# A change to a kernel

A Trainium2 kernel in raw Bass. Each change is traced through the code before it is run; then its result is given, and at the end why.

## The inputs

The reference program's inputs, by name, type and shape:

~~~text
L0_attn_hidden_states: float32 [16, 512, 256]
L0_attn_in_proj_w: float32 [1024, 256]
L0_attn_conv_w: float32 [512, 64, 4]
L0_attn_conv_b: float32 [512]
L0_attn_ln_g: float32 [512]
L0_attn_ln_b: float32 [512]
L0_attn_fc_w: float32 [256, 512]
L0_attn_fc_b: float32 [256]
L0_attn_cproj_w: float32 [512, 256]
L0_attn_cproj_b: float32 [512]
L0_attn_out_w: float32 [256, 512]
L0_ffn_wf: float32 [256, 256]
L0_ffn_uf: float32 [256, 256]
L0_ffn_bf: float32 [256]
L0_ffn_wi: float32 [256, 256]
L0_ffn_ui: float32 [256, 256]
L0_ffn_bi: float32 [256]
L0_ffn_wc: float32 [256, 256]
L0_ffn_uc: float32 [256, 256]
L0_ffn_bc: float32 [256]
L0_ffn_wo: float32 [256, 256]
L0_ffn_uo: float32 [256, 256]
L0_ffn_bo: float32 [256]
L0_ffn_in_c: float32 [256]
L0_c: float32 [16, 256]
L0_wmod: float32 [256, 1536]
L1_attn_w_qkv: float32 [256, 768]
L1_attn_w_out: float32 [256, 256]
L1_attn_head_scales: float32 [16]
L1_attn_head_dirs: float32 [16, 8]
L1_ffn_Wr: float32 [256, 8]
L1_ffn_br: float32 [8]
L1_ffn_W_up: float32 [4, 256, 682]
L1_ffn_b_up: float32 [4, 682]
L1_ffn_W_down: float32 [8, 682, 256]
L1_ffn_b_down: float32 [8, 256]
L1_c: float32 [16, 256]
L1_wmod: float32 [256, 1536]
~~~

## The kernel

This version passes the check below. Parts that the changes do not touch are left out, as marked.

~~~python
from contextlib import ExitStack
import numpy as np
import concourse.bass as bass
from concourse import mybir
F32 = mybir.dt.float32
F32R = mybir.dt.float32r
BF16 = mybir.dt.bfloat16
I32 = mybir.dt.int32
U32 = mybir.dt.uint32
ALU = mybir.AluOpType
ACT = mybir.ActivationFunctionType
AX = mybir.AxisListType
P = 128
NB = 16
T = 512
# ... lines 16 to 18 left out
NT = NB * TT
# ... lines 20 to 24 left out
SHIFT_A, SCALE_A, GATE_A, SHIFT_B, SCALE_B, GATE_B = 0, 2, 4, 6, 8, 10
class Signal:
    def __init__(self, ctx, nc, name, per=1, before=0):
        self.sem = ctx.enter_context(nc.semaphore(name))
        self.per, self.before = per, before
# ... lines 30 to 39 left out
        ps = outer.enter_context(nc.psum_tensor("psum", [P, 8, BANK], F32))
        mem = {
            "x": keep("x_residual", [P, NT, D]),
            "ident": keep("ident", [P, P]),
            "mod0": keep("mod0", [P, 12, NB]),
            "mod1": keep("mod1", [P, 12, NB]),
            "neg_half": keep("neg_half", [P, TT]),
# ... lines 47 to 60 left out
def modulation_stage(nc, t, ps, mem):
    with ExitStack() as ctx:
        def sb(name, shape, dt=F32):
            return ctx.enter_context(nc.sbuf_tensor(name, shape, dt))
# ... lines 65 to 76 left out
        def _(sp):
# ... lines 78 to 82 left out
            sp.dma_start(mem["ident"][:, :], t["ident"]).then_inc(ident_in, 16)
# ... lines 84 to 100 left out
        def _(dve):
            dve.memset(mem["neg_half"][:, :], -0.5).then_inc(consts, 1)
            dve.memset(mem["eps_col"][:, :], EPS).then_inc(consts, 1)
            for l in range(2):
# ... lines 105 to 108 left out
                for j in (SCALE_A, SCALE_B):
                    dve.tensor_scalar(table[:, j:j + 2, :], table[:, j:j + 2, :], 1.0, None, ALU.add).then_inc(raw, 1)
                for n, j in enumerate((GATE_A, GATE_B)):
                    gate = table[:, j:j + 2, :]
                    dve.tensor_scalar(sign[:, n], gate, 0.0, 2.0, ALU.is_ge, ALU.mult).then_inc(signed, 1)
                    dve.wait_ge(signed, 8 * l + 4 * n + 1)
                    dve.tensor_scalar(sign[:, n], sign[:, n], -1.0, None, ALU.add).then_inc(signed, 1)
# ... lines 116 to 121 left out
def mixer_weights(nc, t, ps, mem, w_in, w_conv, w_fc, w_out, w_comb, conv_b, neg_g, fc_bias, gate_bias, ones,
                  ones32, quads):
    with ExitStack() as ctx:
        def sb(name, shape, dt=F32):
            return ctx.enter_context(nc.sbuf_tensor("mw_" + name, shape, dt))
# ... lines 127 to 139 left out
        x_in, big, small = sem("x"), sem("big"), sem("small")
# ... lines 141 to 143 left out
        def _(sp):
# ... lines 145 to 152 left out
            sp.dma_start(f_in[:, :, :], t["in_wT"].rearrange("(k p) n -> p k n", p=P)).then_inc(big, 16)
            sp.dma_start(f_conv[:, :, :], t["conv_blocks"].rearrange("n p m -> p n m")).then_inc(big, 16)
# ... lines 155 to 157 left out
        def _(dve):
# ... lines 159 to 168 left out
            dve.tensor_tensor(fc_bias[:, :], ps[:, 3, 0:DK], fc_b[:, :], ALU.add).then_inc(comb, 1)
# ... lines 170 to 182 left out
        def _(act):
            for n, (f, w) in enumerate(((f_in, w_in), (f_conv, w_conv), (f_out, w_out), (f_fcg, w_fc),
                                        (f_comb, w_comb))):
                if n < 2:
                    act.wait_ge(big, 32)
# ... lines 188 to 210 left out
def mixer_stage(nc, t, ps, mem):
    x, ident, mod = mem["x"], mem["ident"], mem["mod0"]
    with ExitStack() as ctx:
        def sb(name, shape, dt=F32):
            return ctx.enter_context(nc.sbuf_tensor(name, shape, dt))
        def pair(name, shape):
            return sb(name + "_hi", shape, F32R), sb(name + "_lo", shape, F32R)
        def signal(name, per=1, before=0):
            return Signal(ctx, nc, "mx_" + name, per, before)
# ... lines 220 to 253 left out
        def bank(slot):
            return ps[:, slot % 8, :]
# ... lines 256 to 374 left out
        def dve_stats(dve, i):
# ... lines 376 to 383 left out
            dve.tensor_scalar(var_eps[:, :], moments[:, :, 1], EPS, None, ALU.add).then_inc(s_eps.sem, 1)
# ... lines 385 to 402 left out
        def dve_add(dve, i):
            for n in range(2):
                dve.wait_ge(*ot(i, n + 1))
                tiles = x[:, bass.ds(i * TT + 2 * n, 2), :]
                dve.tensor_tensor(tiles, tiles, bank(OUTT + n).rearrange("p (a d) -> p a d", a=2),
                                  ALU.add).then_inc(xs.sem, 1)
        def dve_body(dve, i, first, last_batch):
# ... lines 410 to 415 left out
            for m in range(IK):
# ... lines 417 to 421 left out
                dve.scalar_tensor_tensor(y[:, m, :], bank(CONV + m), conv_b[:, m:m + 1], gate[:, m, :],
                                         ALU.add, ALU.mult).then_inc(ys.sem, 1)
# ... lines 424 to 432 left out
            for m in range(DK):
# ... lines 434 to 437 left out
                dve.scalar_tensor_tensor(fc[:, m, :], mean[:, :], neg_g[:, m:m + 1], bank(FC + m),
                                         ALU.mult, ALU.add).then_inc(fc0.sem, 1)
# ... lines 440 to 466 left out
        def pool_rstd(pool, i):
            pool.wait_ge(*s_eps(i, 1))
            pool.tensor_tensor(rstd[:, :], var_eps[:, :], mem["neg_half"][:, :], ALU.pow).then_inc(s_pow.sem, 1)
# ... lines 470 to 482 left out
        def act_hT(act, i, first):
            for f in range(DK):
# ... lines 485 to 487 left out
                act.activation(hT[:, f, :], bank(LNT + f), ACT.Identity,
                               bias=mod[:, SHIFT_A + f, bass.ds(i, 1)],
                               scale=mod[:, SCALE_A + f, bass.ds(i, 1)]).then_inc(hTf.sem, 1)
# ... lines 491 to 499 left out
        def act_body(act, i, first, last_batch):
# ... lines 501 to 529 left out
            for m in range(DK):
                act.wait_ge(*op(i, m + 1))
                act.nop(nofuse=True)
                act.activation(delta[:, m, :], bank(OUT + m), ACT.Identity,
                               bias=gate_bias[:, m, bass.ds(i, 1)],
                               scale=mod[:, GATE_A + m, bass.ds(i, 1)]).then_inc(dl.sem, 1)
# ... lines 536 to 543 left out
def recurrent_stage(nc, t, ps, mem):
    x, ident, mod = mem["x"], mem["ident"], mem["mod0"]
    STEPS = NB
    with ExitStack() as ctx:
        def sb(name, shape, dt=F32):
            return ctx.enter_context(nc.sbuf_tensor("rc_" + name, shape, dt))
        def pair(name, shape):
            return sb(name + "_hi", shape, F32R), sb(name + "_lo", shape, F32R)
        def signal(name, per=1, before=0):
            return Signal(ctx, nc, "rc_" + name, per, before)
        out_x = sb("out_x", [P, DK, STEPS * T])
        out_c = sb("out_c", [P, DK, T])
        names = ("wf", "wi", "wc", "wo", "uf", "ui", "uc", "uo")
# ... lines 557 to 559 left out
        def signal(name, per=1, before=0):
            return Signal(ctx, nc, "rc_" + name, per, before)
        with ExitStack() as ctx_w:
# ... lines 563 to 565 left out
            small, hi, lo, start = (ctx_w.enter_context(nc.semaphore("rcw_" + n)) for n in ("small", "hi", "lo", "start"))
# ... lines 567 to 594 left out
        with ExitStack() as ctx:
# ... lines 596 to 615 left out
            def bank(slot):
                return ps[:, slot, :]
# ... lines 618 to 621 left out
            def pe_turn(pe, i, first):
# ... lines 623 to 625 left out
                for f in range(DK):
                    for n in range(TT):
                        last = pe.transpose(bank(SIDE + f)[:, n * P:(n + 1) * P], xn[:, n, f * P:(f + 1) * P],
                                            ident[:, :])
                last.then_inc(lnt.sem, 1)
            def pe_inputs(pe, i, first):
                pe.wait_ge(*hTl(i, DK))
                for m in range(DK):
                    for k in range(DK):
                        last = product3(pe, bank(SIDE + m), [v[:, k, m * P:(m + 1) * P] for v in w["wo"]],
# ... lines 636 to 670 left out
            def dve_layer_norm(dve, i, first):
# ... lines 672 to 674 left out
                for n in range(TT):
                    dve.wait_ge(*s_stat(i, n + 1))
                    dve.nop(nofuse=True)
                    dve.bn_aggr(moments[:, n, :], stats[:, n, :]).then_inc(s_mom.sem, 1)
                dve.wait_ge(*s_mom(i, TT))
                dve.tensor_scalar(var_eps[:, :], moments[:, :, 1], EPS, None, ALU.add).then_inc(s_eps.sem, 1)
# ... lines 681 to 697 left out
            def dve_step(dve, i, last_step):
                if not last_step:
                    dve_hT_lo(dve, i + 1)
                for m in range(DK):
# ... lines 702 to 706 left out
                    dve.tensor_tensor(c[:, m, :], gates[F][:, m, :], gates[I][:, m, :], ALU.add).then_inc(cu.sem, 1)
# ... lines 708 to 719 left out
            def pool_rstd(pool, i):
                pool.wait_ge(*s_eps(i, 1))
                pool.tensor_tensor(rstd[:, :], var_eps[:, :], mem["neg_half"][:, :], ALU.pow).then_inc(s_pow.sem, 1)
# ... lines 723 to 728 left out
            def _(pool):
                pool_rstd(pool, 0)
                pool_rstd(pool, 1)
                with pool.Fori(0, STEPS - 2) as i:
                    pool_new(pool, i)
                    pool_rstd(pool, i + 2)
                pool_new(pool, STEPS - 2)
                pool_new(pool, STEPS - 1)
            def act_hT(act, i):
                act.wait_ge(*lnt(i, 1))
                act.nop(nofuse=True)
                for f in range(DK):
                    act.activation(hT[:, f, :], bank(SIDE + f), ACT.Identity,
                                   bias=mod[:, SHIFT_B + f, bass.ds(i, 1)],
                                   scale=mod[:, SCALE_B + f, bass.ds(i, 1)]).then_inc(hTf.sem, 1)
# ... lines 744 to 746 left out
            def act_out(act, i):
                for m in range(DK):
                    act.wait_ge(*op(i, m + 1))
                    act.nop(nofuse=True)
# ... lines 751 to 780 left out
        with ExitStack() as ctx:
# ... lines 782 to 786 left out
            def _(pool):
                def step(i, u, first):
                    if not first:
                        pool.wait_ge(*th(i - 1, u + 1))
                    pool.tensor_tensor(z[u][:, :, :], out_x[:, :, bass.ds((2 * i + u) * T, T)], out_c[:, :, :],
                                       ALU.add).then_inc(zs.sem, 1)
                step(0, 0, True)
                step(0, 1, True)
                with pool.Fori(1, NB // 2) as i:
                    for u in range(2):
# ... lines 797 to 800 left out
                        pool.nop(nofuse=True)
                        pool.tensor_tensor(z[u][:, :, :], out_x[:, :, bass.ds((2 * i + u) * T, T)], out_c[:, :, :],
                                           ALU.add).then_inc(zs.sem, 1)
            @block.scalar
            def _(act):
                def step(i, u, first):
# ... lines 807 to 811 left out
                    act.nop(nofuse=True)
                    for m in range(DK):
                        last = act.activation(d[u][:, m, :], d[u][:, m, :], ACT.Copy,
                                              scale=mod[:, GATE_B + m, bass.ds(2 * i + u, 1)])
# ... lines 816 to 822 left out
            def _(pe):
                def step(i, u, first):
# ... lines 825 to 827 left out
                    for n in range(TT):
                        for f in range(DK):
                            last = pe.transpose(ps[:, 2 * u + n // 2, (n % 2) * D + f * P:(n % 2) * D + (f + 1) * P],
                                                d[u][:, f, n * P:(n + 1) * P], ident[:, :])
# ... lines 832 to 838 left out
            def _(dve):
                with dve.Fori(0, NB // 2) as i:
                    for u in range(2):
                        dve.wait_ge(*tu(i, u + 1))
                        tiles = x[:, bass.ds((2 * i + u) * TT, TT), :]
                        dve.tensor_tensor(tiles, tiles, ps[:, 2 * u:2 * u + 2, :].rearrange(
                            "p k (a d) -> p (k a) d", a=2), ALU.add).then_inc(ad.sem, 1)
# ... lines 846 to 848 left out
HEADS = 16
HD = 16
GROUP = 4
NG = HEADS // GROUP
AHEAD = 7
ATT_SCALE = HD ** -0.5
Q_PARTS = (0, 0, 0, 1, 1, 2)
K_PARTS = (0, 1, 2, 0, 1, 0)
LOADS = ((0, (0, 3), slice(0, 1)), (0, (3, 5), slice(1, 2)), (0, (5, 6), slice(2, 3)),
# ... lines 858 to 864 stand in the diff
        def sem(name):
            return ctx.enter_context(nc.semaphore("aw_" + name))
        f_qT, f_q = sb("qT", [P, DK, D]), sb("q", [P, DK, D])
# ... lines 868 to 874 stand in the diff
        def _(sp):
            sp.dma_start(dirs[:, :], t["head_dirs"]).then_inc(small, 16)
            sp.dma_start(scales[:, :], t["head_scales"]).then_inc(small, 16)
            sp.dma_start(f_qT[:, :, :], t["wqT"].rearrange("(k p) n -> p k n", p=P)).then_inc(small, 16)
            for n, f in enumerate((f_k, f_v)):
# ... lines 880 to 886 stand in the diff
            dve.tensor_scalar(sdirs[:, :], dirs[:, :], scales[:, 0:1], None, ALU.mult).then_inc(fold, 1)
            dve.wait_ge(prod, 1)
            dve.tensor_copy(form[:, :, :], ps[:, 0, :].rearrange("p (k n) -> p k n", k=DK)).then_inc(fold, 1)
            dve.wait_ge(fold, 2)
            for m in range(DK):
                d = form[:, m, m * P:(m + 1) * P]
                dve.scalar_tensor_tensor(d, mem["ident"][:, :], ATT_SCALE, d, ALU.mult, ALU.add).then_inc(fold, 1)
# ... lines 894 to 907 stand in the diff
                if n == 0:
                    act.wait_ge(fold, 5)
                if n == 1:
                    act.wait_ge(big, 64)
                act.activation(w[0][:, :, :], f[:, :, :], ACT.Copy).then_inc(hi, 1)
# ... lines 913 to 925 left out
def attention_stage(nc, t, ps, mem):
    x, ident, mod = mem["x"], mem["ident"], mem["mod1"]
    with ExitStack() as ctx:
        def sb(name, shape, dt=F32):
            return ctx.enter_context(nc.sbuf_tensor("at_" + name, shape, dt))
        def pair(name, shape):
            return sb(name + "_hi", shape, F32R), sb(name + "_lo", shape, F32R)
# ... lines 933 to 944 stand in the diff
        xn = sb("xn", [P, TT, D])
        hT = sb("hT", [P, DK, T])
        rest = hT
        hT_s = pair("hT", [P, DK, T])
        qk_parts = [sb(n, [P, 3, DK, T], BF16) for n in ("q_parts", "k_parts")]
        top = sb("top", [P, HEADS, TT])
        neg_top = sb("neg_top", [HEADS, 3, P], BF16)
        neg_rest = sb("neg_rest", [HEADS, P])
        oT = sb("oT", [P, T])
        recip = sb("recip", [P, TT, GROUP])
# ... lines 955 to 957 left out
        def bank(n):
            return ps[:, n, :]
        MAX0, SIDE_A, PV_BANK, SIDE_B = 3, 5, 6, 7
        MAX_TILES = (((3, 0),), ((2, 0), (0, 384)), ((1, 0),))
        def slot(h):
            return GROUP if h % (2 * GROUP) == GROUP else h % GROUP
        ST_PLACE = {0: (0, 0), 1: (1, 0), 3: (1, 384), 2: (2, 0)}
        P_COL = {0: 0, 1: 512, 3: 896, 2: 1024}
        const = signal("const")
        s_stat, s_mom, s_eps = signal("stat", TT), signal("moments", TT), signal("eps")
        s_pow, s_xn = signal("rstd"), signal("xn", TT)
        lnt, hTf, hTh, hTl = signal("ln_turned"), signal("hT_full", DK), signal("hT_hi", DK), signal("hT_lo", DK)
        vp, ve = signal("v_product", 2), signal("v_kept", 2)
        qp, q1, qr, q2, q3 = (signal(n, 4) for n in ("qk_product", "qk_part1", "qk_rest", "qk_part2", "qk_part3"))
        stored = signal("stored", 16 * N_STORES)
# ... lines 973 to 979 stand in the diff
        block = ctx.enter_context(nc.Block())
        def pe_max(pe, b, h, f):
            if h % GROUP == 0 and f == 0:
                pe.wait_ge(*loaded[h // GROUP](b, loaded[0].per))
            n = 3 * h + f
            if n >= 2:
                pe.wait_ge(*mxr(b, 4 * ((n - 2) // 3) + (1, 3, 4)[(n - 2) % 3]))
            elif not (isinstance(b, int) and b == 0):
                pe.wait_ge(*mxr(b - 1, 4 * HEADS - 1 + n))
# ... lines 989 to 998 stand in the diff
                pe.wait_ge(*row[h // GROUP](b, 48))
            if h:
                pe.wait_ge(*ex(b, 3 * (h - 1) + f + 1))
            elif not first:
                pe.wait_ge(*ex(b - 1, 3 * (HEADS - 1) + f + 1))
# ... lines 1004 to 1016 stand in the diff
                    pe.wait_ge(*oe(b - 1, NG))
            else:
                pe.wait_ge(*oe(b, g))
            for kt in range(TT):
                for hh in range(GROUP):
                    w = T - kt * P
                    last = pe.matmul(bank(PV_BANK)[32 * hh:32 * hh + 32, kt * P:T], values[:, kt, GROUP * g + hh, :],
                                     probs[:, slot(GROUP * g + hh), P_COL[kt]:P_COL[kt] + w], start=(kt == 0), stop=(kt == TT - 1),
                                     tile_position=(0, 32 * hh), skip_group_check=True)
            last.then_inc(pv.sem, 1)
        def pe_values(pe, b):
            for n in range(2):
                for a in range(2):
                    for k in range(DK):
                        tile = slice((2 * n + a) * P, (2 * n + a + 1) * P)
                        last = product3(pe, bank((SIDE_A, SIDE_B)[n])[:, a * D:(a + 1) * D],
                                        [h[:, k, tile] for h in hT_s], [w[:, k, :] for w in wv], k == 0, k == DK - 1)
                last.then_inc(vp.sem, 1)
        def pe_turn_ln(pe, b):
            pe.wait_ge(*s_xn(b, TT))
            for f in range(DK):
                for n in range(TT):
                    last = pe.transpose(bank((SIDE_A, SIDE_B)[f])[:, n * P:(n + 1) * P], xn[:, n, f * P:(f + 1) * P],
                                        ident[:, :])
            last.then_inc(lnt.sem, 1)
        def pe_qk(pe, n):
            w, m = (wq, wk)[n // 2], n % 2
# ... lines 1044 to 1047 left out
        def pe_turn_max(pe, b, g):
            pe.wait_ge(*mxr(b, 4 * GROUP * (g + 1)))
            pe.transpose(bank(PV_BANK)[0:HEADS, 0:P], top[:, GROUP * g:GROUP * (g + 1), :].rearrange("p h q -> p (h q)"),
                         ident[:, :]).then_inc(mtp.sem, 1)
        def pe_turn_o(pe, b, g, side):
            pe.wait_ge(*oe(b, g + 1))
            for n in range(TT):
                last = pe.transpose(bank(side)[:, n * P:(n + 1) * P], oT[:, n * P:(n + 1) * P], ident[:, :])
            last.then_inc(otp.sem, 1)
        def pe_turn_tok(pe, b, f):
            pe.wait_ge(*on(b, NG))
            for n in range(TT):
                last = pe.transpose(bank((SIDE_A, SIDE_B)[f])[:, n * P:(n + 1) * P], o_tok[:, n, f * P:(f + 1) * P],
                                    ident[:, :])
            last.then_inc(yp.sem, 1)
        def pe_out(pe, b, m):
            pe.wait_ge(*yl(b, DK))
            for k in range(DK):
                last = product3(pe, bank((SIDE_A, SIDE_B)[m]), [v[:, k, m * P:(m + 1) * P] for v in wo],
                                [h[:, k, :] for h in o_s], k == 0, k == DK - 1)
            last.then_inc(wp.sem, 1)
        def pe_turn_delta(pe, b, n):
            pe.wait_ge(*dl(b, DK))
            for a in range(2):
                for f in range(DK):
                    tile = slice((2 * n + a) * P, (2 * n + a + 1) * P)
                    last = pe.transpose(bank(SIDE_B)[:, a * D + f * P:a * D + (f + 1) * P], delta[:, f, tile], ident[:, :])
            last.then_inc(hp.sem, 1)
        def pe_batch(pe, i, first, last):
            for h in range(HEADS):
                for f in range(3):
                    if f == 2 and h % GROUP == 0 and not (first and h == 0):
                        pe.wait_ge(*neg(i, 4 * (h // GROUP + 1)))
                        pe_pv(pe, *((i, h // GROUP - 1) if h else (i - 1, NG - 1)))
                    pe_scores(pe, i, h, f, first)
                    if h + AHEAD < HEADS:
                        pe_max(pe, i, h + AHEAD, f)
                    elif not last:
                        pe_max(pe, i + 1, h + AHEAD - HEADS, f)
                if h % GROUP == 1 and not (last and h + GROUP > HEADS):
                    g = h // GROUP
# ... lines 1089 to 1138 left out
        def _(pe):
# ... lines 1140 to 1150 left out
            pe.wait_ge(const.sem, 3)
# ... lines 1152 to 1167 left out
        def dve_stats(dve, b):
# ... lines 1169 to 1171 left out
            for n in range(TT):
                dve.wait_ge(*s_stat(b, n + 1))
                dve.nop(nofuse=True)
                dve.bn_aggr(moments[:, n, :], stats[:, n, :]).then_inc(s_mom.sem, 1)
            dve.wait_ge(*s_mom(b, TT))
            dve.tensor_scalar(var_eps[:, :], moments[:, :, 1], EPS, None, ALU.add).then_inc(s_eps.sem, 1)
        def dve_norm(dve, b, first=False):
# ... lines 1179 to 1183 left out
                dve.tensor_scalar(xn[:, n, :], tile, moments[:, n, 0:1], rstd[:, n:n + 1],
                                  ALU.subtract, ALU.mult).then_inc(s_xn.sem, 1)
        def dve_max(dve, b, h, fills=(0, 1, 2)):
            for f in fills:
                tiles, n = MAX_TILES[f], 3 * h + f
# ... lines 1189 to 1196 stand in the diff
                dve.tensor_tensor(hT_s[1][:, f, :], hT[:, f, :], hT_s[0][:, f, :].bitcast(F32),
                                  ALU.subtract).then_inc(hTl.sem, 1)
        def dve_neg_max(dve, b, g, first=False):
            src, k = bank(PV_BANK)[0:HEADS, 0:P], 4 * g
# ... lines 1201 to 1211 left out
        def dve_normal(dve, b, g, side):
            src = bank(side).rearrange("p (q h c) -> p q h c", q=TT, h=GROUP)
# ... lines 1214 to 1218 left out
            out = o_tok[:, :, g * GROUP * HD:(g + 1) * GROUP * HD].rearrange("p q (h c) -> p q h c", h=GROUP)
            dve.tensor_tensor(out, src[:, :, :, 0:HD], recip[:, :, :].unsqueeze(3).to_broadcast([P, TT, GROUP, HD]),
# ... lines 1221 to 1234 left out
        def dve_add(dve, b, n):
            dve.wait_ge(*hp(b, n + 1))
            tiles = x[:, bass.ds(b * TT + 2 * n, 2), :]
            dve.tensor_tensor(tiles, tiles, bank(SIDE_B).rearrange("p (a d) -> p a d", a=2), ALU.add).then_inc(xs.sem, 1)
        def dve_batch(dve, i, first, last, norm):
            for h in range(HEADS):
# ... lines 1241 to 1244 left out
                elif h + AHEAD < HEADS:
                    dve_max(dve, i, h + AHEAD)
                elif not last:
                    dve_max(dve, i + 1, h + AHEAD - HEADS)
                if h % GROUP == 1 and not (last and h + GROUP > HEADS):
                    g = h // GROUP
# ... lines 1251 to 1266 left out
                if h == 8 and norm:
                    dve_stats(dve, i + 2)
                if h == 11 and norm:
# ... lines 1270 to 1273 left out
        def _(dve):
# ... lines 1275 to 1281 left out
            dve.memset(k_stack[STACK:STACK + 3, :, :], 1.0).then_inc(const.sem, 1)
            dve.memset(values[:, :, :, HD:HD + 1], 1.0).then_inc(const.sem, 1)
            dve.memset(values[:, :, :, HD + 1:], 0.0).then_inc(const.sem, 1)
# ... lines 1285 to 1298 left out
        def act_exp(act, b, h, first):
            g = h // GROUP - (1 if h % GROUP == 0 else 0)
# ... lines 1301 to 1304 left out
            for f, w in enumerate((512, 512, 256)):
                act.wait_ge(*stp(b, 3 * h + f + 1))
                act.activation(probs[:, slot(h), 512 * f:512 * f + w], bank(f)[:, 0:w], ACT.Exp).then_inc(ex.sem, 1)
# ... lines 1308 to 1312 left out
        def act_values(act, b):
            for n in range(2):
                act.wait_ge(*vp(b, n + 1))
                act.activation(values[:, 2 * n:2 * n + 2, :, 0:HD].rearrange("p a h c -> p a h c"),
                               bank((SIDE_A, SIDE_B)[n]).rearrange("p (a h c) -> p a h c", a=2, h=HEADS),
                               ACT.Copy).then_inc(ve.sem, 1)
        def act_hT(act, b):
# ... lines 1320 to 1322 left out
            act.nop(nofuse=True)
            for f in range(DK):
                act.activation(hT[:, f, :], bank((SIDE_A, SIDE_B)[f]), ACT.Identity,
                               bias=mod[:, SHIFT_A + f, bass.ds(b, 1)],
                               scale=mod[:, SCALE_A + f, bass.ds(b, 1)]).then_inc(hTf.sem, 1)
# ... lines 1328 to 1342 left out
        def act_delta(act, b, m):
            act.wait_ge(*wp(b, m + 1))
            act.nop(nofuse=True)
            act.activation(delta[:, m, :], bank((SIDE_A, SIDE_B)[m]), ACT.Copy,
                           scale=mod[:, GATE_A + m, bass.ds(b, 1)]).then_inc(dl.sem, 1)
        def act_batch(act, i, first, last):
            for h in range(HEADS):
                act_exp(act, i, h, first)
                if h % GROUP == 0 and not (first and h == 0):
                    act_keep_oT(act, *((i, h // GROUP - 1) if h else (i - 1, NG - 1)))
# ... lines 1353 to 1377 left out
            b = NB - 1
            act_keep_oT(act, b, NG - 1)
            act_o_hi(act, b)
            for m in range(DK):
                act_delta(act, b, m)
# ... lines 1383 to 1390 stand in the diff
        @block.gpsimd
        def _(pool):
# ... lines 1393 to 1402 stand in the diff
            sp.wait_ge(*q3(b, 2 * side + 2))
            for j in range(3):
                for m in range(2):
                    sp.dma_start(parts_dram[side, j, :, 8 * m:8 * m + 8, :].rearrange("c h t -> h c t"),
                                 qk_parts[side][:, j, m, :]).then_inc(stored.sem, 16)
        def sp_load(sp, b, g):
            if not (isinstance(b, int) and b == 0):
                sp.wait_ge(*stp(b - 1, 3 * GROUP * (g + 1)))
            if g == 0:
                sp.wait_ge(*stored(b, stored.per))
            for side, n, parts in LOADS:
                src = parts_dram[side, parts, :, GROUP * g:GROUP * (g + 1), :]
                if src.shape[0] == 1 and n[1] - n[0] > 1:
                    src = src.to_broadcast([n[1] - n[0], HD, GROUP, T])
                sp.dma_start((q_stack, k_stack)[side][n[0] * HD:n[1] * HD, GROUP * g:GROUP * (g + 1), :], src
                             ).then_inc(loaded[g].sem, 16)
        def sp_row(sp, b, g):
            sp.wait_ge(*neg(b, 4 * (g + 1)))
            for j in range(3):
                sp.dma_start(q_stack[STACK + j:STACK + j + 1, GROUP * g:GROUP * (g + 1), :].rearrange(
# ... lines 1423 to 1458 left out
def router_stage(nc, t, ps, mem, rows_dram, logits):
    x, ident, mod = mem["x"], mem["ident"], mem["mod1"]
    with ExitStack() as ctx:
        def sb(name, shape, dt=F32):
            return ctx.enter_context(nc.sbuf_tensor("ro_" + name, shape, dt))
        def signal(name, per=1, before=0):
            return Signal(ctx, nc, "ro_" + name, per, before)
# ... lines 1466 to 1497 left out
        def _(pe):
            def turn(b, u, first):
# ... lines 1500 to 1503 left out
                for f in range(DK):
                    for n in range(TT):
                        last = pe.transpose(ps[:, 4 * u + f, n * P:(n + 1) * P], xn[u][:, n, f * P:(f + 1) * P], ident[:, :])
                last.then_inc(lnt.sem, 1)
            def route(b, u, first):
# ... lines 1509 to 1521 left out
                for n in range(TT):
                    for f in range(DK):
                        last = pe.transpose(ps[:, 4 * u + 2 + n // 2, (n % 2) * D + f * P:(n % 2) * D + (f + 1) * P],
                                            hT[u][:, f, n * P:(n + 1) * P], ident[:, :])
# ... lines 1526 to 1542 left out
        def _(dve):
            def statistics(b, u):
# ... lines 1545 to 1547 left out
                for n in range(TT):
                    dve.wait_ge(*s_stat(b, n + 1))
                    dve.nop(nofuse=True)
                    dve.bn_aggr(moments[u][:, n, :], stats[u][:, n, :]).then_inc(s_mom.sem, 1)
                dve.wait_ge(*s_mom(b, TT))
                dve.tensor_scalar(var_eps[u][:, :], moments[u][:, :, 1], EPS, None, ALU.add).then_inc(s_eps.sem, 1)
            def norm(b, u, first):
# ... lines 1555 to 1561 left out
            def keep_logits(b, u):
                dve.wait_ge(*lgp(b, 1))
                dve.tensor_tensor(logits[:, bass.ds(b * TT, TT), :],
                                  ps[:, 4 * u, 0:TT * EXPERTS].rearrange("p (n e) -> p n e", e=EXPERTS),
                                  b_r[:, :].unsqueeze(1).to_broadcast([P, TT, EXPERTS]), ALU.add).then_inc(lgs.sem, 1)
# ... lines 1567 to 1569 left out
            norm(0, 0, True)
            dve.wait_ge(*s_xn(0, TT))
            statistics(2, 0)
            norm(1, 1, True)
            with dve.Fori(0, NB // 2 - 2) as i:
                for u in range(2):
# ... lines 1576 to 1578 left out
                    norm(b + 2, u, False)
# ... lines 1580 to 1583 left out
            for u in range(2):
                norm(b + 2 + u, u, False)
# ... lines 1586 to 1590 left out
        def _(pool):
            def steps(b, u, first):
# ... lines 1593 to 1597 left out
                pool.nop(nofuse=True)
                for f in range(DK):
                    last = pool.tensor_tensor(diag[u][:, f, :], ident[:, :],
# ... lines 1601 to 1609 left out
        def _(act):
            def modulate(b, u, first):
# ... lines 1612 to 1614 left out
                act.nop(nofuse=True)
                for f in range(DK):
                    last = act.activation(hT[u][:, f, :], ps[:, 4 * u + f, :], ACT.Identity,
                                          bias=mod[:, SHIFT_B + f, bass.ds(b, 1)],
                                          scale=mod[:, SCALE_B + f, bass.ds(b, 1)])
# ... lines 1620 to 1641 left out
def choose_stage(nc, t, ps, mem, rows_dram, logits, index, staging, out):
    ident = mem["ident"]
    with ExitStack() as ctx:
        def sb(name, shape, dt=F32):
            return ctx.enter_context(nc.sbuf_tensor("ch_" + name, shape, dt))
        def sem(name):
            return ctx.enter_context(nc.semaphore("ch_" + name))
        top, total = sb("top", [P, NT]), sb("total", [P, NT])
# ... lines 1650 to 1655 left out
        same, before = sb("same", [P, P]), sb("before", [P, P])
# ... lines 1657 to 1675 left out
        consts, s, e1, turned, cnt, counted, made, took, done = (sem(n) for n in (
            "consts", "steps", "exp", "turned", "count", "counted", "made", "took", "done"))
# ... lines 1678 to 1707 left out
        def _(dve):
# ... lines 1709 to 1713 left out
            then(dve.tensor_reduce(top[:, :], logits[:, :, :], AX.X, ALU.max))
            then(dve.tensor_tensor(prob[:, :, :], logits[:, :, :], top[:, :].unsqueeze(2).to_broadcast([P, NT, EXPERTS]),
# ... lines 1716 to 1733 left out
            base = n[0]
            with dve.Fori(0, ROUNDS) as i:
                dve.wait_ge(s, i * 3 + base)
# ... lines 1737 to 1741 left out
                for c in range(3):
                    dve.tensor_scalar(hit[c][:, :], val[:, :], cand[:, c:c + 1].bitcast(F32), 0.0, ALU.is_ge, ALU.add,
                                      accum_out=count[:, c:c + 1]).then_inc(cnt, 1)
                dve.wait_ge(counted, i + 1)
                dve.tensor_scalar(reached[:, :], ps[:, 1, 0:3], float(CAP), 0.0, ALU.is_ge, ALU.add,
                                  accum_out=n_reached[:, :]).then_inc(s, 1)
                dve.wait_ge(s, i * 3 + (base + 1))
                dve.tensor_scalar(step[:, :], n_reached[:, :], units[:, bass.ds(i, 1)], None, ALU.mult).then_inc(s, 1)
                dve.wait_ge(s, i * 3 + (base + 2))
# ... lines 1751 to 1753 left out
            then(dve.tensor_scalar(above[:, :], val[:, :], thr[:, :].bitcast(F32), 0.0, ALU.is_gt, ALU.add,
                                   accum_out=counts[:, 0:1]))
            then(dve.tensor_scalar(equal[:, :], val[:, :], thr[:, :].bitcast(F32), 0.0, ALU.is_equal, ALU.add,
                                   accum_out=counts[:, 1:2]))
# ... lines 1758 to 1804 left out
        def _(pe):
# ... lines 1806 to 1824 left out
            def add_up(c, first, final):
                for j in range(TT):
                    pe.wait_ge(m_sems[j], c + 1)
                    for e in range(EXPERTS):
                        w = 2 * SLOTS
                        rhs = facts[:, j, bass.ds(c, 1), e, :, :].rearrange("p c v a -> p (c v a)")
                        last = pe.matmul(ps[:, 6, e * w:(e + 1) * w], match[j][:, e, :], rhs,
                                         start=(first and j == 0 and e == 0), stop=(final and j == TT - 1),
                                         skip_group_check=True)
# ... lines 1834 to 1847 left out
def expert_stage(nc, t, ps, mem, rows_dram, index, staging, out):
    rows_out = out.rearrange("b t d -> (b t) d")
    ident = mem["ident"]
    PER_LOOP = PER_GROUP * CHUNKS
    with ExitStack() as ctx:
        def sb(name, shape, dt=F32):
            return ctx.enter_context(nc.sbuf_tensor("ex_" + name, shape, dt))
        def pair(name, shape):
            return sb(name + "_hi", shape, F32R), sb(name + "_lo", shape, F32R)
        def signal(name, per=1, before=0):
            return Signal(ctx, nc, "ex_" + name, per, before)
# ... lines 1859 to 1882 left out
        def _(pool):
# ... lines 1884 to 1893 left out
            def scatter(n, e, c):
# ... lines 1895 to 1898 left out
                for a in range(TT):
                    pool.indirect_dma_start(
                        out=rows_out, out_offset=bass.IndirectOffsetOnAxis(
                            ap=index[:, e, c * TT + a:c * TT + a + 1], axis=0),
                        in_=result[n % 2][:, a, :], in_offset=None, compute_op=ALU.add).then_inc(scat.sem, 16)
# ... lines 1904 to 1969 left out
        def _(dve):
# ... lines 1971 to 1983 left out
            def group(g, first, final):
                for m in range(PER_LOOP):
# ... lines 1986 to 1999 left out
                    for a in range(TT):
# ... lines 2001 to 2004 left out
                        dve.tensor_tensor(summed[:, a, :], ps[:, 6 + a // 2, (a % 2) * D:(a % 2 + 1) * D],
                                          b_down[:, bass.ds(g * PER_GROUP + m // CHUNKS, 1), :].rearrange(
                                              "p e d -> p (e d)"), ALU.add).then_inc(sm.sem, 1)
# ... lines 2008 to 2093 left out
def _layout(i):
    c = np.ascontiguousarray
    def col(name):
# ... lines 2097 to 2111 left out
    later = np.triu(np.ones((P, P), bool), 1)
    masks = np.where(np.stack([later, later.T]), np.float32(-3.0e38), np.float32(0.0))
# ... lines 2114 to 2120 left out
    before = same & (row < col_no)
# ... lines 2122 to 2135 left out
        "before": before.astype(np.float32), "iota": np.tile(np.arange(P, dtype=np.float32), (P, 1)),
# ... lines 2137 to 2152 left out
~~~

## The check

Each version is built for the chip and then run in the instruction-level simulator with its race detector on. The run must end, and the outputs must be finite and agree with the reference within bounds. A version can fail by a data race, a semaphore race, a deadlock, NaN or inf, wrong values, a read of memory that it has not written, or a refusal by the build. The simulator fills memory that was never written with NaN and refuses most reads of bytes that still belong to an earlier tile.

## Change 1, to the kernel above

~~~diff
--- before.py
+++ after.py
@@ -858,7 +858,8 @@
          (1, (0, 3), slice(0, 3)), (1, (3, 5), slice(0, 2)), (1, (5, 6), slice(0, 1)))
 N_STORES = 2 * 3 * 2
 STACK = len(Q_PARTS) * HD
-def attention_weights(nc, t, ps, mem, wq, wk, wv, wo, ident_b, mask_q, mask_k):
+LOWEST = -3.0e38
+def attention_weights(nc, t, ps, mem, wq, wk, wv, wo, later):
     with ExitStack() as ctx:
         def sb(name, shape, dt=F32):
             return ctx.enter_context(nc.sbuf_tensor("aw_" + name, shape, dt))
@@ -868,7 +869,6 @@
         f_k, f_v, f_o = sb("k", [P, DK, D]), sb("v", [P, DK, D]), sb("o", [P, DK, D])
         dirs, sdirs, scales = sb("dirs", [HEADS, D]), sb("sdirs", [HEADS, D]), sb("scales", [HEADS, 1])
         form = sb("form", [P, DK, D])
-        masks = sb("masks", [P, 2, P])
         small, big, fold, prod, hi, lo, const = (sem(n) for n in ("small", "big", "fold", "prod", "hi", "lo", "const"))
         block = ctx.enter_context(nc.Block())
         @block.sync
@@ -880,7 +880,7 @@
                 sp.dma_start(f[:, :, :], t["w_qkv"][:, (n + 1) * D:(n + 2) * D].rearrange(
                     "(k p) n -> p k n", p=P)).then_inc(big, 16)
             sp.dma_start(f_o[:, :, :], t["w_out1"].rearrange("(k p) n -> p k n", p=P)).then_inc(big, 16)
-            sp.dma_start(masks[:, :, :], t["masks"].rearrange("n p m -> p n m")).then_inc(big, 16)
+            sp.dma_start(later[:, T - P:T], t["masks"][0]).then_inc(big, 16)
         @block.vector
         def _(dve):
             dve.wait_ge(small, 48)
@@ -894,14 +894,12 @@
             dve.wait_ge(prod, 2)
             dve.tensor_copy(f_q[:, :, :], ps[:, 1, :].rearrange("p (k n) -> p k n", k=DK)).then_inc(fold, 1)
             dve.wait_ge(big, 64)
-            dve.tensor_copy(ident_b[:, :], mem["ident"][:, :]).then_inc(const, 1)
-            dve.tensor_copy(mask_q[:, :], masks[:, 0, :]).then_inc(const, 1)
-            dve.tensor_copy(mask_k[:, :], masks[:, 1, :]).then_inc(const, 1)
+            dve.memset(later[:, 0:T - P], 0.0).then_inc(const, 1)
             for n, (f, w) in enumerate(((f_q, wq), (f_k, wk), (f_v, wv), (f_o, wo))):
                 dve.wait_ge(hi, n + 1)
                 dve.tensor_tensor(w[1][:, :, :], f[:, :, :], w[0][:, :, :].bitcast(F32), ALU.subtract).then_inc(lo, 1)
             dve.wait_ge(lo, 4)
-            dve.wait_ge(const, 3)
+            dve.wait_ge(const, 1)
         @block.scalar
         def _(act):
             for n, (f, w) in enumerate(((f_q, wq), (f_k, wk), (f_v, wv), (f_o, wo))):
@@ -933,12 +931,12 @@
         def signal(name, per=1, before=0):
             return Signal(ctx, nc, "at_" + name, per, before)
         wq, wk, wv, wo = (pair(n, [P, DK, D]) for n in ("wq", "wk", "wv", "wo"))
-        ident_b, mask_q, mask_k = (sb(n, [P, P], BF16) for n in ("ident_b", "mask_q", "mask_k"))
-        attention_weights(nc, t, ps, mem, wq, wk, wv, wo, ident_b, mask_q, mask_k)
+        later = sb("later", [P, T])
+        attention_weights(nc, t, ps, mem, wq, wk, wv, wo, later)
         parts_dram = nc.dram_tensor("qk_parts", (2, 3, HD, HEADS, T), BF16, kind="Internal").ap()
         q_stack = sb("q_stack", [P, HEADS, T], BF16)
         k_stack = sb("k_stack", [P, HEADS, T], BF16)
-        probs = sb("probs", [P, GROUP + 1, 1280])
+        probs = sb("probs", [P, GROUP + 1, 3 * T])
         values = sb("values", [P, TT, HEADS, 32])
         stats, moments = sb("stats", [P, TT, 6]), sb("moments", [P, TT, 2])
         var_eps, rstd = sb("var_eps", [P, TT]), sb("rstd", [P, TT])
@@ -973,7 +971,7 @@
         loaded = [signal(f"loaded{g}", 16 * len(LOADS)) for g in range(NG)]
         mxp, mxr = signal("max_scores", 3 * HEADS), signal("max", 4 * HEADS)
         mtp, neg, row = signal("max_turned", NG), signal("neg_max", 4 * NG), [signal(f"max_row{g}", 48) for g in range(NG)]
-        stp, ex = signal("scores", 3 * HEADS), signal("exp", 3 * HEADS)
+        stp, ex, cut = signal("scores", 3 * HEADS), signal("exp", 3 * HEADS), signal("exp_causal", HEADS)
         pv, oe, otp, rc, on = (signal(n, NG) for n in ("pv", "oT_kept", "oT_turned", "recip", "o_normal"))
         yp, yh, yl = signal("o_turned", DK), signal("o_hi", DK), signal("o_lo", DK)
         wp, dl, hp, xs = signal("out_product", DK), signal("delta", DK), signal("delta_turned", 2), signal("x_added", 2)
@@ -989,10 +987,8 @@
             for qt, col in MAX_TILES[f]:
                 w = (qt + 1) * P
                 out = bank(MAX0 + n % 2)[:, col:col + w]
-                pe.matmul(out, q_stack[0:STACK, h, qt * P:(qt + 1) * P], k_stack[0:STACK, h, 0:w],
-                          start=True, stop=True)
-                last = pe.matmul(bank(MAX0 + n % 2)[:, col + w - P:col + w], ident_b[:, :], mask_q[:, :],
-                                 start=False, stop=True, skip_group_check=True)
+                last = pe.matmul(out, q_stack[0:STACK, h, qt * P:(qt + 1) * P], k_stack[0:STACK, h, 0:w],
+                                 start=True, stop=True)
             last.then_inc(mxp.sem, 1)
         def pe_scores(pe, b, h, f, first):
             if h % GROUP == 0 and f == 0:
@@ -1004,13 +1000,11 @@
             for kt in ((0,), (1, 3), (2,))[f]:
                 bk, col = ST_PLACE[kt]
                 w = T - kt * P
-                pe.matmul(bank(bk)[:, col:col + w], k_stack[0:STACK + 3, h, kt * P:(kt + 1) * P],
-                          q_stack[0:STACK + 3, h, kt * P:T], start=True, stop=True)
-                last = pe.matmul(bank(bk)[:, col:col + P], ident_b[:, :], mask_k[:, :],
-                                 start=False, stop=True, skip_group_check=True)
+                last = pe.matmul(bank(bk)[:, col:col + w], k_stack[0:STACK + 3, h, kt * P:(kt + 1) * P],
+                                 q_stack[0:STACK + 3, h, kt * P:T], start=True, stop=True)
             last.then_inc(stp.sem, 1)
         def pe_pv(pe, b, g):
-            pe.wait_ge(*ex(b, 3 * GROUP * (g + 1)))
+            pe.wait_ge(*cut(b, GROUP * (g + 1)))
             if g == 0:
                 pe.wait_ge(*ve(b, 2))
                 if not (isinstance(b, int) and b == 0):
@@ -1189,8 +1183,11 @@
                 dve.wait_ge(*mxp(b, n + 1))
                 for qt, col in tiles:
                     w = (qt + 1) * P
-                    dve.tensor_reduce(top[:, h, qt:qt + 1], bank(MAX0 + n % 2)[:, col:col + w], AX.X,
-                                      ALU.max).then_inc(mxr.sem, 1)
+                    dve.nop(nofuse=True)
+                    scores = bank(MAX0 + n % 2)[:, col:col + w]
+                    dve.tensor_tensor_reduce(out=scores, in0=scores, in1=later[:, T - w:T], scale=1.0, scalar=LOWEST,
+                                             op0=ALU.add, op1=ALU.max,
+                                             accum_out=top[:, h, qt:qt + 1]).then_inc(mxr.sem, 1)
         def dve_hT_lo(dve, b):
             for f in range(DK):
                 dve.wait_ge(*hTh(b, f + 1))
@@ -1383,8 +1380,17 @@
         def pool_rstd(pool, b):
             pool.wait_ge(*s_eps(b, 1))
             pool.tensor_tensor(rstd[:, :], var_eps[:, :], mem["neg_half"][:, :], ALU.pow).then_inc(s_pow.sem, 1)
-        def pool_qk3(pool, b):
-            for n in range(4):
+        def pool_cut(pool, b, h):
+            pool.wait_ge(*ex(b, 3 * h + 3))
+            pool.nop(nofuse=True)
+            first = probs[:, slot(h), :].rearrange("p (f c) -> p f c", c=T)[:, :, 0:P]
+            pool.affine_select(first, first, pattern=[[0, 3], [1, P]], compare_op=ALU.is_ge, fill=0.0, base=0,
+                               channel_multiplier=-1)
+            fourth = probs[:, slot(h), P_COL[3]:P_COL[3] + P]
+            pool.affine_select(fourth, fourth, pattern=[[1, P]], compare_op=ALU.is_ge, fill=0.0, base=0,
+                               channel_multiplier=-1).then_inc(cut.sem, 1)
+        def pool_qk3(pool, b, pieces=range(4)):
+            for n in pieces:
                 pool.wait_ge(*q2(b, n + 1))
                 pool.tensor_tensor(qk_parts[n // 2][:, 2, n % 2, :], rest[:, n % 2, :], qk_parts[n // 2][:, 1, n % 2, :],
                                    ALU.subtract).then_inc(q3.sem, 1)
@@ -1393,10 +1399,17 @@
             pool_rstd(pool, 0)
             pool_rstd(pool, 1)
             pool_qk3(pool, 0)
+            def pool_batch(pool, i, last, norm):
+                for h in range(HEADS):
+                    pool_cut(pool, i, h)
+                    if h in (3, 4) and not last:
+                        pool_qk3(pool, i + 1, (2 * (h - 3), 2 * (h - 3) + 1))
+                    if h == 9 and norm:
+                        pool_rstd(pool, i + 2)
             with pool.Fori(0, NB - 2) as i:
-                pool_qk3(pool, i + 1)
-                pool_rstd(pool, i + 2)
-            pool_qk3(pool, NB - 1)
+                pool_batch(pool, i, False, True)
+            pool_batch(pool, NB - 2, False, False)
+            pool_batch(pool, NB - 1, True, False)
         def sp_store(sp, b, side):
             if side == 0 and not (isinstance(b, int) and b == 0):
                 sp.wait_ge(*loaded[NG - 1](b - 1, loaded[0].per))
~~~

### Trace

1. Hunks in order.
   - `attention_weights` takes `later` instead of `ident_b, mask_q, mask_k`, and `LOWEST` is added.
   - The `masks` staging buffer goes. A DMA fills `later[:, 384:512]` from `t["masks"][0]`.
   - Three DVE copies become one memset of `later[:, 0:384]`, and the `const` wait goes from 3 to 1.
   - `later` is [P, 512] F32, and `probs` grows from 1280 to 1536 columns per slot.
   - A signal `cut` (HEADS per batch) is added.
   - `pe_max` and `pe_scores` lose their mask matmuls.
   - `pe_pv` waits on `cut` instead of `ex`.
   - `dve_max` uses `tensor_tensor_reduce` in place in PSUM.
   - Pool gains `pool_cut`, and `pool_qk3` and `pool_rstd` are interleaved among the cuts.

2. Is `later` written before its first read? The `big` DMAs are f_k, f_v, f_o and the new one: 4 × 16 = 64, so `wait_ge(big, 64)` still counts exactly. The memset covers 0:384 and increments the local `const` once; `dve.wait_ge(const, 1)` matches. The only reader is DVE, the queue that made both waits. Columns 384:512 come from the DMA, so all 512 are written. The later `pe.wait_ge(const.sem, 3)` belongs to the stage's own signal, fed by the three DVE memsets of `k_stack` and `values`, which stay.

3. Does the mask line up? `masks[0]` is `triu(1)`: row p, column c > p holds -3e38. In `pe_max` the partitions are queries and the columns keys. For qt = 0, w = 128 and `later[:, 384:512]` is the triangle alone. For qt = 2, w = 384 and the slice is 128:512: 256 zeros, then the triangle over the diagonal block. For qt = 3, w = 512. All correct. The sum -3e38 + score stays inside fp32.

4. Is the new DVE instruction legal? `in0` and `out` are fp32 PSUM, `in1` is SBUF. The Trainium skill's PSUM page allows one PSUM tensor input and four-byte writes, so the operands stand. Only one SBUF tensor input exists, so the quadrant hang does not apply. The accumulator starts at `LOWEST` with max and lands in `top[:, h, qt:qt + 1]`. In-place output stays at the same addresses with the same step. An accumulator output appears in `choose_stage` also, on `tensor_scalar`; the exact builder form of `tensor_tensor_reduce` is not shown, a small residue.

5. Do the `mxr` counts hold? One increment per tile, 1 + 2 + 1 = 4 per head, as `4 * HEADS` and the (1, 3, 4) table expect. For n = 2 PE waits `mxr` for n = 0, value 1, before writing bank 3 again. DVE now also writes that bank, but the same increment follows that write. In fill 1 the two tiles are columns 0:384 and 384:512, disjoint.

6. Do the lost mask matmuls disturb accumulation? Each remaining matmul has `start=True` and covers its own columns with no later accumulate. Clearing bits in the bank harms nothing. `last` is now the last plain matmul, so `stp` and `mxp` still rise once per fill.

7. Which columns does `pool_cut` touch? `P_COL` is 0:0, 1:512, 3:896, 2:1024. Splitting 1536 columns as f = 3, c = 512 and taking 0:128 gives 0:128, 512:640, 1024:1152, the diagonals of key tiles 0, 1, 2. `fourth` is 896:1024, tile 3. The exps write 0:512, 512:1024 and 1024:1280, so 1280:1536 is unwritten and also unread. The predicate is c - p >= 0: query c, key p, keep key <= query. That is the right side.

8. Could exp of an unmasked future score become inf? The subtracted maximum covers causal keys only, so a future score may exceed it; overflow needs a difference above about 88. `affine_select` replaces rather than multiplies, so no NaN would reach PV. Layer-normalised inputs with 16-wide heads make 88 improbable, though the spread of the weights is not shown. This stays a residual risk of an inf on the way.

9. Is PV ordered after both selects? Only the second increments `cut`. The two touch disjoint columns. The skill's PSUM page calls the GpSimd queue strict FIFO, and its GPSIMD page says each core takes instruction N+1 after its share of N. Both selects cover all partitions with each core on its own 16, so completion of the second on all cores follows the first's share on each. No cross-core partition is read.

10. Can ACT overwrite a slot before its cut? Slots: group 0 uses 0,1,2,3; group 1 uses 4,1,2,3; group 2 uses 0,1,2,3; group 3 uses 4,1,2,3. The reuse wait of `act_exp` is in lines 1301 to 1304, left out; the printed `g` expression fits a wait on an earlier group's `pv`. PV of group g now waits `cut(b, 4(g+1))`, so any wait on `pv` also covers the cuts. PV's old wait on `ex` is implied, because `pool_cut` waits `ex(b, 3h+3)`.

11. Does the reordered Pool queue deadlock? At h = 3 Pool does cut 3, then waits `q2(i+1, 1)` and `(2)`; at h = 4 cut 4, then pieces 2 and 3. PV(0) at PE head 4 fill 2 needs cuts 0 to 3, all ahead of that wait. PV(1) at head 8 fill 2 needs cuts 4 to 7, behind it. So q2 of batch i+1 must come without PV(1). The lines that place q1 and q2 are left out (1089 to 1138, 1353 onward). A bound exists: PE at head 9 fill 0 calls `pe_max(i+1, 0, 0)`, which waits `loaded`, which waits `stored`, which waits q3. Hence the q products were already issued before that point, after a store and load of DRAM latency. A placement after PV(1) in head 8 would close a cycle.

12. Does `pool_rstd` at h = 9 block? It follows cut 9, needing exp 9 and PV(1). DVE makes `s_eps(i+2)` through `dve_stats` at h = 8 and starts the norm at h = 11. Scores 8 to 11 need negated maxima of group 2, which by the printed condition is turned around h = 5. DVE reaches h = 8 without s_pow(i+2), so no cycle shows.

13. Do the Pool trips sum up? qk3 of batch 0 is in the prologue; the loop covers i+1 = 1 to 14; `pool_batch(NB - 2, False, False)` covers 15; the last does cuts only. rstd: 0, 1, then 2 to 15. Cuts: 16 per batch for 16 batches, which `cut(NB-1, 16)` needs at the tail.

14. Space: `probs` +5120 bytes, `later` +2048, three bf16 tiles -768, so +6400 per partition; the staging was temporary. The printed buffers of the stage with the resident `x` come to roughly 200 KiB if the unseen lines hold what their names suggest, against about 208 KiB. The total cannot be formed exactly, so a refusal remains possible.

15. Weighing: no fault is certain. The riskiest new access is Pool's in-place rewrite of `probs` between ACT and PE, closed by `pe.wait_ge(*cut(b, GROUP * (g + 1)))` and `pool.wait_ge(*ex(b, 3 * h + 3))`. Residual risks, in order met, are space or the builder form, then the Pool interleave, then overflow. The forecast is a pass.

Verdict before the run: it passes the check (chance of passing: 77 in 100).

### Result

The version produced NaN or inf.

~~~text
NonfiniteError: dt.float32@psum_set:[[4096, 128], [1, 512]]_acted has 56 nonfinite elements, 0.08544921875%
~~~

## Trying a fix

Step 8 found it: 56 of the 128 × 512 elements (0.085%) that an ACT read of PSUM produced are nonfinite, likely `act_exp`'s Exp of unmasked future scores. A repair must cap scores before Exp; doing it on ACT keeps the mask off PE.

~~~diff
--- before.py
+++ after.py
@@ -973,4 +973,5 @@
         mtp, neg, row = signal("max_turned", NG), signal("neg_max", 4 * NG), [signal(f"max_row{g}", 48) for g in range(NG)]
         stp, ex, cut = signal("scores", 3 * HEADS), signal("exp", 3 * HEADS), signal("exp_causal", HEADS)
+        capped = signal("scores_capped", 3 * HEADS)
         pv, oe, otp, rc, on = (signal(n, NG) for n in ("pv", "oT_kept", "oT_turned", "recip", "o_normal"))
         yp, yh, yl = signal("o_turned", DK), signal("o_hi", DK), signal("o_lo", DK)
@@ -1302,5 +1303,8 @@
             for f, w in enumerate((512, 512, 256)):
                 act.wait_ge(*stp(b, 3 * h + f + 1))
-                act.activation(probs[:, slot(h), 512 * f:512 * f + w], bank(f)[:, 0:w], ACT.Exp).then_inc(ex.sem, 1)
+                act.activation(bank(f)[:, 0:w], bank(f)[:, 0:w], ACT.Relu, scale=-1.0).then_inc(capped.sem, 1)
+                act.wait_ge(*capped(b, 3 * h + f + 1))
+                act.activation(probs[:, slot(h), 512 * f:512 * f + w], bank(f)[:, 0:w], ACT.Exp,
+                               scale=-1.0).then_inc(ex.sem, 1)
         def act_keep_oT(act, b, g):
             act.wait_ge(*pv(b, g + 1))
~~~

`Relu` of the negated score, then `Exp` with scale -1.0, gives exp(min(score, 0)): never above 1, and unchanged for causal scores except rounding above zero. `capped` rises once per fill and orders ACT's write before its read; PE reuses the bank only after `ex`. SBUF is unchanged, with one more semaphore. A wrong accumulated maximum or a Pool cycle that the infinity hid could still show. A pass is likely. Chance of passing: 77 in 100.

The patched version passed the check.

The pass confirms that the overflow was at `Exp`, and that the cuts, counts and SBUF total hold in the check; the patched version was not run on a chip. The patch cures the fault, since no exponent exceeds zero, and the causal cut stays on Pool. It adds a second ACT pass per fill over all `w` columns, though future keys stand only in the first 128 of each key tile. A cap is not the only repair, as the try has it: masking the future scores before `Exp`, as `mask_k` did, also met the check.

## Why change 1 failed

The rule comes from the check: an activation result may not be nonfinite, whatever later overwrites it. Before the change the `mask_k` matmul of `pe_scores` protected the line, by adding about -3e38 to future scores ahead of `Exp`. `pool_cut` comes only after `ex`. Whether a chip is harmed is unclear: if `affine_select` replaces with `fill=0.0`, PV sees finite values.

The trace in hindsight. Step 8 found the place and let it go: "Layer-normalised inputs with 16-wide heads make 88 improbable". That bound was assumed. The printed loads and copies suggest that the query weights are built from `head_dirs`, `head_scales` and `wqT`, by matmuls in lines left out, and nothing printed limits the spread of the scores.

The printed code pointed the other way. The subtracted maximum covers only columns up to the query, so query 0 of a batch is normalised by one key's score while the 127 future keys of its diagonal block go through `Exp`; later key tiles skip that query, since `pe_scores` takes queries from `kt * P` on. Over 16 heads and 16 batches the largest excess matters, not a typical one.

Step 8 also reasoned that `affine_select` removes the inf before PV. That bears on the output alone; the check as stated at the top fails on NaN or inf, and the activation comes first. Step 15 called Pool's rewrite of `probs` the riskiest new access and listed overflow last among the residual risks, after space or the builder form and the Pool interleave. The patched version kept all of those and passed, so overflow was the one that mattered.

To carry over. When a causal mask moves from before an exponential to after it, while the subtracted maximum still covers only the unmasked keys, bound the masked scores against that maximum; otherwise the exponential can give inf, even if a later select would discard it.
